# A change to a kernel

A Trainium2 kernel in raw Bass for eight cores. Each change is traced through the code before it is run; then its result is given, and at the end why.

## The inputs

From the reference program:

~~~python
kernel_name = 'mk_conv_seq_d4_conv_nhwc256_r4_e3513c'
~~~

The reference program's inputs, by name, type and shape, before any split over the cores:

~~~text
x: float32 [8, 56, 56, 64]
L0_conv_w_theta: float32 [64, 32]
L0_conv_b_theta: float32 [32]
L0_conv_w_phi: float32 [64, 32]
L0_conv_b_phi: float32 [32]
L0_conv_w_g: float32 [64, 32]
L0_conv_b_g: float32 [32]
L0_conv_w_out: float32 [32, 64]
L0_conv_b_out: float32 [64]
L1_conv_Wq: float32 [64, 64]
L1_conv_Wk: float32 [64, 64]
L1_conv_Wv1: float32 [64, 64]
L1_conv_Wv2: float32 [64, 64]
L1_conv_Wo: float32 [64, 64]
L1_conv_W1: float32 [64, 128]
L1_conv_b1: float32 [128]
L1_conv_W2: float32 [128, 64]
L1_conv_b2: float32 [64]
L1_conv_g_agg: float32 [64]
L1_conv_be_agg: float32 [64]
L1_conv_g_out: float32 [64]
L1_conv_be_out: float32 [64]
L2_conv_wqkv1: float32 [384, 64]
L2_conv_a1: float32 [1, 16]
L2_conv_g1: float32 [64]
L2_conv_b1: float32 [64]
L2_conv_wqkv2: float32 [384, 64]
L2_conv_a2: float32 [1, 16]
L2_conv_g2: float32 [64]
L2_conv_b2: float32 [64]
L2_conv_wqkv3: float32 [384, 64]
L2_conv_a3: float32 [1, 16]
L2_conv_g3: float32 [64]
L2_conv_b3: float32 [64]
L2_conv_wqkv4: float32 [384, 64]
L2_conv_a4: float32 [1, 16]
L2_conv_g4: float32 [64]
L2_conv_b4: float32 [64]
L2_conv_proj_w: float32 [64, 320]
L2_conv_proj_b: float32 [64]
L2_conv_gp: float32 [64]
L2_conv_bp: float32 [64]
L2_conv_edge_skel: int32 [2, 49]
L2_conv_edge_cay: int32 [2, 120]
L3_conv_w1: float32 [2, 8, 8, 8]
L3_conv_b1: float32 [2, 8, 8]
L3_conv_w2: float32 [2, 8, 8, 8]
L3_conv_b2: float32 [2, 8, 8]
~~~

## The kernel

This version passes the check below. Parts that the changes do not touch are left out, as marked.

~~~python
from contextlib import ExitStack
import numpy as np
import concourse.bass as bass
from concourse import mybir
F32 = mybir.dt.float32
BF16 = mybir.dt.bfloat16
ALU = mybir.AluOpType
ACT = mybir.ActivationFunctionType
AX = mybir.AxisListType
CORES = 8
B, H, W, C = 1, 56, 56, 64
N = H * W
P = 128
def on_chip(nc, ctx, signals, stage):
    def buffer(name, shape, dt=F32):
        return ctx.enter_context(nc.sbuf_tensor(f"{stage}_{name}", shape, dt))
    def semaphore(name):
        return signals.enter_context(nc.semaphore(f"{stage}_{name}"))
    return buffer, semaphore, ctx.enter_context(nc.psum_tensor(f"{stage}_banks", [P, 8, 512], F32))
def shifted(ap, offset, dims):
    return bass.AP(ap.tensor, ap.offset + offset, [list(ap.ap[0])] + [list(d) for d in dims])
def wait_for(engine, signal, value):
    if value > 0:
        engine.wait_ge(signal, value)
X_FIRST = 8
X_PARTS = (2, 4)
def load_rows(queue, dst, x, first, rest):
    ROW, NT = 64, H // 2
    pixel = lambda u, t, rows, tiles: bass.AP(x.tensor, x.offset + (2 * t + u) * W * C, [[C, rows], [2 * W * C, tiles], [1, C]])
    for u in range(2):
        queue.dma_start(dst[ROW * u:ROW * u + ROW, 0:X_FIRST, :], pixel(u, 0, ROW, X_FIRST)).then_inc(first, 16)
    queue.dma_start(dst[0:ROW, X_FIRST:NT, :], pixel(0, X_FIRST, ROW, NT - X_FIRST)).then_inc(rest, 16)
# ... lines 33 to 40 stand in the diff
    ROW = 64
    NQ = 8 * W
    QC = N // NQ
    PER = NQ // TT
    KT = [P] * (N // P) + [N % P]
# ... lines 46 to 79 stand in the diff
    def emptied(n):
        e = OWNER[JOBS[n][0]]
        return e, sum(OWNER[what] == e for what, _ in JOBS[:n + 1])
# ... lines 83 to 89 stand in the diff
        projected = [sb("theta", [P, N]), sb("phi", [P, N])]
        less, ones_b = sb("less", [LESS, N], BF16), sb("ones_b", [LESS, P], BF16)
        g = sb("g", [P, NK, A])
        part, nmax, left = sb("part", [TT, PER, QC]), sb("nmax", [TT, PER]), sb("left", [TT, 2, PER])
        nmax_cols = sb("nmax_cols", [TT, PER, 2, D], BF16)
        probs = sb("probs", [P, 4, NQ])
        warm = sb("warm", [P, 512], BF16)
        y = sb("y", [64 + A, 2, PER * 2, ROW])
        rec = sb("rec", [P, NT])
# ... lines 99 to 105 stand in the diff
        score_mm, probs_ready, pv_done = sem("score_mm"), sem("probs_ready"), sem("pv_done")
# ... lines 107 to 115 stand in the diff
            load_later(sp)
        @block.tensor
        def _(pe):
            on_bank = {}
            def free(bank):
                if bank in on_bank:
                    e, count = emptied(on_bank[bank])
                    pe.wait_ge(out_of[e], count)
            def side_job(n):
                what, m = JOBS[n]
                bank = ps[:, BANK[n], :]
                free(BANK[n])
                on_bank[BANK[n]] = n
                if what == "T" and m == 0:
                    pe.wait_ge(ident_in, 16)
                    pe.wait_ge(x_first, 16 * X_PARTS[0])
                if what == "T" and m == X_FIRST // PER:
                    pe.wait_ge(x_rest, 16 * X_PARTS[1])
                if what == "T":
                    for k in range(PER):
                        mm = pe.transpose(bank[0:C, k * P:(k + 1) * P], x_in[:, m * PER + k, :], ident[:, :])
# ... lines 137 to 151 stand in the diff
                    c, kc, t = m
                    pe.wait_ge(act_out, max(emptied(AT["P", (THETA, c)])[1], emptied(AT["P", (PHI, kc)])[1]))
                    r, q = D * GROUP[n], c * NQ + t * TT
                    mm = pe.matmul(bank[0:TT, 0:NQ], projected[THETA][r:r + D, q:q + TT], projected[PHI][r:r + D, kc * NQ:(kc + 1) * NQ], start=True, stop=True)
                if what == "R":
                    pe.wait_ge(nmax_ready, m + 1)
                    if m == 0:
                        pe.wait_ge(cleared, CLEARED)
                        pe.wait_ge(ident_b_made, 1)
                    for t in range(PER):
                        mm = pe.matmul(bank[0:LESS, t * TT:(t + 1) * TT], nmax_cols[:, t, :, :].rearrange("q r d -> q (r d)")[:, 0:LESS], ident_b[0:TT, 0:TT], start=True, stop=True)
                if what == "Y":
                    pe.wait_ge(y_ready, m + 1)
                    for k in range(PER):
                        mm = pe.matmul(bank[:, k * (C + 1):(k + 1) * (C + 1)], y[:, m % 2, 2 * k:2 * k + 2, :].rearrange("p r w -> p (r w)"), wo[:, :], start=True, stop=True)
                mm.then_inc(side_mm, 1)
            def at_of(c, m):
                return ps[0:KT[m], S_BANKS[tile_of(c, m) % 3], 0:NQ]
            def scores(n):
                c, u = n // PAIRS, n % PAIRS
                cols = slice(c * NQ, (c + 1) * NQ)
                if u == 0:
                    pe.wait_ge(act_out, emptied(AT["P", (THETA, c)])[1])
                if n == 0:
                    pe.wait_ge(act_out, emptied(AT["P", (PHI, QC - 1)])[1])
                for m in pair(u):
                    i = tile_of(c, m)
                    if i < 3:
                        free(S_BANKS[i])
                    else:
                        pe.wait_ge(probs_ready, i - 2)
                    r = D * (m % 2)
                    pe.matmul(at_of(c, m), projected[PHI][r:r + D, m * P:m * P + KT[m]], projected[THETA][r:r + D, cols], start=True, stop=False)
            def less_maxima(n):
                c, u = n // PAIRS, n % PAIRS
                if u == 0:
                    pe.wait_ge(act_out, emptied(AT["R", c])[1])
                for m in pair(u):
                    r = D * (m % 2)
                    pe.matmul(at_of(c, m), ones_b[r:r + PIECES, 0:KT[m]], less[r:r + PIECES, c * NQ:(c + 1) * NQ], start=False, stop=True).then_inc(score_mm, 1)
            def values(n):
# ... lines 193 to 199 stand in the diff
                    pe.wait_ge(y_ready, c - 1)
                for m in pair(u):
# ... lines 202 to 214 stand in the diff
                jobs = list(range(at, at + len(beside[n])))
                at += len(jobs)
                if n + 1 < UNITS:
                    scores(n + 1)
                for j in jobs[:2]:
                    side_job(j)
                if n + 1 < UNITS:
                    less_maxima(n + 1)
                if n < UNITS:
                    values(n)
                for j in jobs[2:]:
                    side_job(j)
# ... lines 227 to 242 stand in the diff
                if what in "TPGR":
                    act.wait_ge(side_mm, n + 1)
                if what == "T":
                    act.activation(xT[0:C, m * NQ:(m + 1) * NQ].rearrange("p (r w) -> p r w", w=W),
                                   bank[0:C, :].rearrange("p (r w) -> p r w", w=ROW)[:, :, 0:W], ACT.Copy).then_inc(act_out, 1)
                if what == "P":
                    which, c = m
# ... lines 250 to 260 stand in the diff
            for n in range(UNITS + 1):
                if n < UNITS:
                    c, u = n // PAIRS, n % PAIRS
                    for m in pair(u):
                        i = tile_of(c, m)
                        act.wait_ge(score_mm, i + 1)
                        if i >= 4:
                            act.wait_ge(pv_done, unit_of(i - 4) + 1)
                        act.activation(probs[0:KT[m], i % 4, :], ps[0:KT[m], S_BANKS[i % 3], 0:NQ], ACT.Exp).then_inc(probs_ready, 1)
                if n:
                    for _ in beside[n - 1]:
                        side_job(at)
                        at += 1
            for _ in beside[UNITS]:
                side_job(at)
                at += 1
# ... lines 277 to 291 stand in the diff
                what, m = JOBS[n]
                if what == "A":
                    c, kc, t = m
                    dve.wait_ge(side_mm, n + 1)
                    dve.tensor_reduce(part[:, t, kc:kc + 1], ps[0:TT, BANK[n], 0:NQ], AX.X, ALU.max).then_inc(dve_out, 1)
                    if (kc, t) == (QC - 1, PER - 1):
                        dve.wait_ge(dve_out, emptied(n)[1])
                        maxima(c)
                if what == "Y":
                    tokens_out(m, n)
            def maxima(c):
                STEPS = 5
                dve.tensor_reduce(nmax[:, :], part[:, :, :], AX.X, ALU.max, negate=True).then_inc(nmax_step, 1)
                rest = nmax[:, :]
                for n in range(PIECES):
                    dve.wait_ge(nmax_step, c * STEPS + 2 * n + 1)
                    ins = dve.tensor_copy(nmax_cols[:, :, :, n], rest.unsqueeze(2).broadcast_to([TT, PER, 2]))
                    if n == PIECES - 1:
                        ins.then_inc(nmax_ready, 1)
                        break
                    ins.then_inc(nmax_step, 1)
                    dve.wait_ge(nmax_step, c * STEPS + 2 * n + 2)
                    dve.tensor_tensor(left[:, n, :], rest, nmax_cols[:, :, 0, n], ALU.subtract).then_inc(nmax_step, 1)
                    rest = left[:, n, :]
            def sums_out(c):
                dve.wait_ge(pv_done, (c + 1) * PAIRS)
                for r in (0, 64):
                    ins = dve.tensor_copy(y[r:r + A, c % 2, :, 0:W], ps[r:r + A, 6 + c % 2, 0:NQ].rearrange("p (r w) -> p r w", w=W))
                ins.then_inc(y_ready, 1)
            def tokens_out(c, n):
                pt = ps[:, BANK[n], 0:PER * (C + 1)].rearrange("p (k a) -> p k a", a=C + 1)
                ts = slice(c * PER, (c + 1) * PER)
# ... lines 324 to 326 left out
                dve.tensor_tensor(o[:, ts, :], pt[:, :, 0:C], rec[:, ts].unsqueeze(2).broadcast_to([P, PER, C]), ALU.mult).then_inc(dve_out, 1)
                dve.wait_ge(dve_out, emptied(n)[1])
                dve.tensor_tensor(o[:, ts, :], o[:, ts, :], x_in[:, ts, :], ALU.add).then_inc(out_ready, 1)
            for n in range(len(early)):
                side_job(n)
            at = len(early)
            for n in range(UNITS + 1):
                if n == (QC - 1) * PAIRS + 4:
                    make_later(dve)
                if n and n % PAIRS == 0:
                    sums_out(n // PAIRS - 1)
                for _ in beside[n]:
                    side_job(at)
                    at += 1
        @block.gpsimd
        def _(pool):
            pool.memset(xT[C:C + 1, :], 1.0).then_inc(ones_made, 1)
            pool.wait_ge(ones_made, 1)
            clear_later(pool)
def triangle_stage(nc, signals, tokens, turned_or_nodes, k):
    HEADS, DK = 8, 8
    HH = HEADS // 2
    ROW = 64
    TT = 2 * ROW
# ... lines 351 to 355 left out
    GR = 4
    IIS = H // GR
    UI = 8
    NU = H // UI
# ... lines 360 to 362 left out
    UNITS = 2 * NU
    T_PER = -(-H // 4 // NU)
    PREP_BANKS = (0, 1, 6, 7)
    S_BANKS = (2, 3, 4, 5)
# ... lines 367 to 369 left out
    GT = T2 // 2
# ... lines 371 to 374 left out
    ident, smask, qmask, wk, wq, wv, wo, w1, w2, b1c, rows, ones = (k[n] for n in ("ident", "smask", "qmask", "wk", "wq", "wv", "wo", "w1", "w2", "b1c", "rows", "ones"))
    with ExitStack() as ctx:
        sb, sem, ps = on_chip(nc, ctx, signals, "tri")
        x_t = tokens
        third = turned_or_nodes
        xT = third[0:C, :]
        S = sb("S", [P, HH + 1, JP, W])
# ... lines 382 to 397 left out
        A = [S[:, HH - p, 0:IIS, :].rearrange("p j l -> p (j l)") for p in range(HH)]
# ... lines 399 to 404 left out
        pads_cleared, v1s_cleared, woz_made = sem("pads_cleared"), sem("v1s_cleared"), sem("woz_made")
        prep_mm, prep_act, prep_dve = sem("prep_mm"), sem("prep_act"), sem("prep_dve")
        s_mm, s_act, s_dve = sem("s_mm"), sem("s_act"), sem("s_dve")
        mx_done, sub_done, exp_done = sem("mx_done"), sem("sub_done"), sem("exp_done")
        t_mm, t_out, v1s_done = sem("t_mm"), sem("t_out"), sem("v1s_done")
        dve_unit, pool_unit, dve_used, pool_used = sem("dve_unit"), sem("pool_unit"), sem("dve_used"), sem("pool_used")
        sum_mm, rsum_done, pair_done = sem("sum_mm"), sem("rsum_done"), sem("pair_done")
        wo_mm, wo_out, y_mm, ln = sem("wo_mm"), sem("wo_out"), sem("y_mm"), sem("ln")
        centred, squared, var_ready, log_ready, rstd_ready = (sem(n) for n in ("centred", "squared", "var_ready", "log_ready", "rstd_ready"))
        h_ready, hT_mm, hT_out, hid_mm, hid_out, f_mm, out_ready = (sem(n) for n in (
# ... lines 415 to 418 left out
        PREP = [("T", c) for c in range(NC)] + [(what, c) for c in range(NC) for what in "KQ"] + [("V1", c) for c in range(NC)] + [("V2", c) for c in range(NC)]
# ... lines 420 to 440 left out
        def _(pe):
            def emptied(n):
                e, count = prepared(n)
                pe.wait_ge(prep_by[e], count)
            def prepare(n):
                what, c = PREP[n]
# ... lines 447 to 468 left out
            for j in range(H):
                n = j // 2
                if j % 2 == 0 and n >= len(S_BANKS):
                    e, count = s_emptied(n - len(S_BANKS))
                    pe.wait_ge(s_by[e], count)
# ... lines 474 to 490 left out
            for e in ("act", "dve"):
                pe.wait_ge(s_by[e], S_BY.count(e))
# ... lines 493 to 573 left out
        def keys_queries(engine, e):
            for what, c in PREP:
                if what in "KQ" and PREP_BY[what](c) == e:
# ... lines 577 to 579 left out
                    for m in range(HH if what == "K" else 2):
                        if what == "K":
                            ins = scaled_copy(engine, e, km[:, slot(m), cols], pt, smask[:, m:m + 1])
                        else:
                            ins = scaled_copy(engine, e, qT[:, m, cols], pt, qmask[:, m:m + 1])
                    ins.then_inc(prep_by[e], 1)
        def scores_out(engine, e):
            for n in range(H // 2):
                if S_BY[n] == e:
# ... lines 589 to 591 left out
                    ins = engine.activation(to, src, ACT.Copy) if e == "act" else engine.tensor_copy(to, src)
                    ins.then_inc(s_by[e], 1)
        @block.scalar
        def _(act):
# ... lines 596 to 599 left out
            for c in range(NC):
                act.activation(xT[:, c * CH:(c + 1) * CH].rearrange("p (r w) -> p r w", w=W),
                               taken(("T", c))[0:C, :].rearrange("p (r w) -> p r w", w=ROW)[:, :, 0:W], ACT.Copy).then_inc(prep_act, 1)
            keys_queries(act, "act")
            scores_out(act, "act")
            for c in range(NC):
                act.activation(v1p[:, 8 * c:8 * c + 8, :], taken(("V1", c)).rearrange("p (k c) -> p k c", c=C), ACT.Copy).then_inc(prep_act, 1)
# ... lines 607 to 611 left out
            for c in range(NC):
                pt = taken(("V2", c))
                for d2 in range(2):
                    src = pt[64 * d2:64 * d2 + 64, :].rearrange("p (l h q d) -> p h q l d", l=8, h=HEADS, d=2)
                    for h2_ in range(2):
                        hs = slice(4 * h2_, 4 * h2_ + 4)
                        ins = act.activation(v2s[64 * d2:64 * d2 + 64, hs, :, 8 * c:8 * c + 8].rearrange("p h q l -> p (h q) l"),
                                             src[:, hs, :, :, d2].rearrange("p h q l -> p (h q) l"), ACT.Copy)
                ins.then_inc(prep_act, 1)
            act.wait_ge(v1s_cleared, 1)
            for p in range(HH):
                for tj in range(H // 4):
                    act.wait_ge(t_mm, p * (H // 4) + tj + 1)
                    for s in (1, 0):
                        ins = act.activation(turned(p, s)[:, :, 4 * tj:4 * tj + 4],
                                             ps[:, tj % 2, :].rearrange("p (l s n) -> p s n l", l=4, s=2)[:, s], ACT.Copy)
                    ins.then_inc(t_out, 1)
                for s in (1, 0):
# ... lines 630 to 632 left out
                    for d2 in range(2):
                        r0 = 64 * d2
                        ins = act.activation(shifted(v1s[s][r0:r0 + 64, 0, 0, :], s * DK + d2, [[4 * DK * (s + 1), H], [DK * (s + 1) + 2, 4]]),
                                             shifted(v1p[r0:r0 + 64, 0, :], (s * HH + p) * DK + d2, [[C, H], [2, 4]]), ACT.Copy)
                    ins.then_inc(v1s_done, 1)
                if p + 1 < HH:
                    exponentials(p + 1)
            for n in range(4):
                hf, gp = n // 2, n % 2
                act.wait_ge(wo_mm, n + 1)
                for m in range(2):
                    ins = act.activation(shifted(yT[0:C, :], (2 * gp + m + hf * (IIS // 2) * GR) * ROW, [[GR * ROW, IIS // 2], [1, W]]),
                                         ps[64 * m:64 * m + C, n % 2, 0:HC].rearrange("p (i l) -> p i l", l=W), ACT.Copy)
                ins.then_inc(wo_out, 1)
# ... lines 647 to 659 left out
            for h_ in range(2):
# ... lines 661 to 665 left out
                for c in cs:
                    a, b = FT[c]
                    act.wait_ge(hT_mm, c + 1)
                    act.activation(hT[0:C, a * TT:b * TT], ps[0:C, c % 2, 0:(b - a) * TT], ACT.Copy).then_inc(hT_out, 1)
# ... lines 670 to 681 left out
        def _(pool):
# ... lines 683 to 699 left out
            for g in range(GR):
                pool.tensor_copy(woz[32 * g:32 * g + 32, g, :, :], wo[32 * g:32 * g + 32, :, :]).then_inc(woz_made, 1)
        @block.vector
        def _(dve):
            def maxima(p):
                dve.tensor_reduce(mx[:, p % 2, :], S[:, slot(p), 0:H, :].rearrange("q j l -> q l j"), AX.X, ALU.max).then_inc(mx_done, 1)
            def less_maxima(p):
                dve.wait_ge(mx_done, p + 1)
                dve.tensor_tensor(S[:, slot(p), 0:H, :], S[:, slot(p), 0:H, :], mx[:, p % 2, :].unsqueeze(1).broadcast_to([P, H, W]), ALU.subtract).then_inc(sub_done, 1)
# ... lines 709 to 719 left out
            for e in ("act", "dve"):
                dve.wait_ge(s_by[e], S_BY.count(e))
# ... lines 722 to 744 left out
            def step(ins):
                nonlocal steps
                ins.then_inc(ln, 1)
                steps += 1
            def spread(src, dst, half_):
# ... lines 750 to 755 left out
                dve.tensor_tensor(dst[:, ts, :], src[:, ts, :], stat[:, 1, ts].unsqueeze(2).broadcast_to([P, T2, C]), ALU.add).then_inc(centred, 1)
# ... lines 757 to 802 left out
def triangle_constants(nc, ctx, signals, a, nodes):
    DK, HH, GR = 8, 4, 4
    SCALE = 1.0 / float(DK) ** 0.5
    buffer = lambda name, shape: ctx.enter_context(nc.sbuf_tensor(f"tri_{name}", shape, F32))
    sem = lambda name: signals.enter_context(nc.semaphore(f"tri_{name}"))
# ... lines 808 to 813 left out
    loaded, cleared, made = sem("loaded"), sem("cleared"), sem("made")
    w = lambda name: a["L1_conv_" + name]
    CLEARED = 5
    LOADS = 4 + 6 + 2 * GR + 3 + 2 * 2
    def load(queue):
        n = 0
        queue.wait_ge(cleared, CLEARED)
# ... lines 821 to 834 left out
    def clear(pool):
        for n, (dst, value) in enumerate(((k["mask"][:, :], 0.0), (wide[:, :, :], 0.0), (k["rows"][:, :, :], 0.0), (k["wo"][:, :, :], 0.0), (nodes, 0.0))):
            pool.memset(dst, value).then_inc(cleared, 1)
            pool.wait_ge(cleared, n + 1)
    def make(dve):
        dve.memset(k["ones"][:, :, :], 0.0).then_inc(made, 1)
        dve.wait_ge(made, 1)
# ... lines 842 to 844 left out
        dve.tensor_tensor(k["smask"][:, :], k["mask"][:, 0:HH], k["mask"][:, HH:2 * HH], ALU.add).then_inc(made, 1)
        dve.tensor_reduce(k["qmask"][:, :], k["mask"][:, :].rearrange("p (s h) -> p s h", s=2), AX.X, ALU.add)
        dve.wait_ge(made, 2)
        dve.tensor_scalar(k["smask"][:, :], k["smask"][:, :], SCALE, None, ALU.mult)
    return k, load, clear, make
def graph_stage(nc, signals, nodes, tokens, ident, k_):
    L = 4
    HEADS, DH = 8, 8
    EPS = 1e-5
    STREAMS = 2
# ... lines 855 to 862 left out
    GT = 7
    NG = T2 // GT
    PAIRS = T2 // 2
# ... lines 866 to 887 left out
    LK = STREAMS * L
    with ExitStack() as ctx:
        sb, sem, ps = on_chip(nc, ctx, signals, "gat")
        wqk_, wvp_, wlast, ablk, rows, half, one, gat, scat = (k_[n] for n in ("wqk", "wvp", "wlast", "ablk", "rows", "half", "one", "gather", "scatter"))
        xa = nodes.rearrange("p (k n t c) -> p k n t c", k=STREAMS, n=2, c=C)
        X, acc = xa[:, :, 0], xa[:, :, 1]
        xT = sb("xT", [P, STREAMS, PAIRS, P])
# ... lines 895 to 907 left out
        cleared = sem("cleared")
        spare_rows_zero = sem("spare_rows_zero")
        x_new = sem("x_new")
        xg_mm, xg_out, z_mm, az_done, expz_done, lnz_done, z_done, s_mm = (sem(n) for n in ("xg_mm", "xg_out", "z_mm", "az_done", "expz_done", "lnz_done", "z_done", "s_mm"))
        smax_done, s_sub, s_exp = sem("smax_done"), sem("s_sub"), sem("s_exp")
        turn_mm, proj_mm, xT_out, v2_out, acc_done = (sem(n) for n in ("turn_mm", "proj_mm", "xT_out", "v2_out", "acc_done"))
        st_mm, st_out, sig_mm, sig_done, v2g_mm, msg_done, agg_mm, agg_done = (
            sem(n) for n in ("st_mm", "st_out", "sig_mm", "sig_done", "v2g_mm", "msg_done", "agg_mm", "agg_done"))
        ln, root, sq_done, cent, var_ready, rstd_ready, normed, gained = (
            sem(n) for n in ("ln", "root", "sq_done", "cent", "var_ready", "rstd_ready", "normed", "gained"))
# ... lines 918 to 922 left out
        def _(pe):
# ... lines 924 to 949 left out
            def front(l, k):
# ... lines 951 to 988 left out
                if l == 0 and k == 0:
                    wait(cleared, NCLEAR)
                    pe.matmul(ps[:, 6, :], ident[:, :], msg[:, :, :, :].rearrange("p b t c -> p (b t c)")[:, 0:512], start=True, stop=True).then_inc(spare_rows_zero, 1)
# ... lines 992 to 1056 left out
        def _(act):
            act.wait_ge(cleared, NCLEAR)
            act.preload_act_table_set("natural_log_exp_and_others")
            def nodes_by_channels(l, k):
                for j in range(NT_):
                    act.wait_ge(turn_mm, xt_base(l, k) + j + 1)
                    act.activation(xT[:, k, 4 * j:min(4 * j + 4, PAIRS), :], ps[:, TURN_BANKS[j % len(TURN_BANKS)], 0:P * min(4, PAIRS - 4 * j)].rearrange("p (m n) -> p m n", n=P), ACT.Copy).then_inc(xT_out, 1)
            def scores_by_edge(l, k):
# ... lines 1065 to 1067 left out
                for j, (s_, t0, nt, nq) in enumerate(TURNS[l]):
                    act.wait_ge(st_mm, turned + j + 1)
                    act.activation(shifted(sT[0:E[l], k, 0, 0, :], (4 * s_ * TJ[g] + t0) * 16, [[8, 2 * nt], [TJ[g] * 16, nq], [1, HEADS]]),
                                   ps[0:E[l], 7, 0:2 * nt * P].rearrange("p (m g h) -> p m g h", g=4, h=32)[:, :, 0:nq, 0:HEADS], ACT.Copy).then_inc(st_out, 1)
            def front(l, k):
# ... lines 1073 to 1100 left out
                for j in range(NP_):
                    act.wait_ge(acc_done, (l * STREAMS + k) * NP_ + j + 1)
                    act.activation(v2[:, k, 2 * j:2 * j + 2, :], ps[:, Z_BANKS[j % ZB], 0:384].rearrange("p (m n) -> p m n", n=192)[:, :, 2 * C:3 * C], ACT.Copy).then_inc(v2_out, 1)
# ... lines 1104 to 1128 left out
        def _(pool):
            def row(n):
                return rows[:, n, :].unsqueeze(1).broadcast_to([P, T2, C])
            def layer_norm_end(n, k, gain):
                beside = k and n < LK - 1
# ... lines 1134 to 1146 left out
        def _(dve):
            clear = lambda ap, v=0.0: dve.memset(ap, v).then_inc(cleared, 1)
            clear(sT[:, :, :, :, :])
            clear(msg[:, :, :, :])
            dve.wait_ge(cleared, NCLEAR)
# ... lines 1152 to 1154 left out
            def front(l, k):
# ... lines 1156 to 1166 left out
                def less_maxima(s_):
# ... lines 1168 to 1172 left out
                    dve.tensor_tensor(se[:, k, s_, 0:CW[l]].rearrange("p (m e) -> p m e", e=E[l]), pt,
                                      smax[:, k, s_, 0:m].unsqueeze(2).broadcast_to([P, m, E[l]]), ALU.subtract).then_inc(s_sub, 1)
# ... lines 1175 to 1216 left out
            def step(ins):
                nonlocal steps
                ins.then_inc(ln, 1)
# ... lines 1220 to 1238 left out
            def back(l, k):
# ... lines 1240 to 1253 left out
                def sums_out(gr):
                    dve.wait_ge(agg_mm, lk * 2 * NG + 2 * gr + 2)
                    r = rs[:, GT * HEADS * gr:GT * HEADS * (gr + 1)].unsqueeze(2).broadcast_to([P, GT * HEADS, DH])
                    ins = dve.tensor_tensor(y[:, GT * gr:GT * gr + GT, :].rearrange("p t (h d) -> p (t h) d", d=DH),
                                            ps[:, 4 + gr % 2, 0:GT * C].rearrange("p (n d) -> p n d", d=DH), r, ALU.mult)
                    ins.then_inc(agg_done, 1)
# ... lines 1260 to 1286 left out
            for k in range(STREAMS):
# ... lines 1288 to 1294 left out
                dve.tensor_tensor(y[:, :, :], acc[:, k, :, :], rows[:, 2 * L, :].unsqueeze(1).broadcast_to([P, T2, C]), ALU.add).then_inc(ln, 1)
# ... lines 1296 to 1302 left out
def graph_constants(nc, ctx, signals, a):
    L, BETA, J = 4, 0.8, W + 7
# ... lines 1305 to 1307 left out
    buffer = lambda name, shape, dt=F32: ctx.enter_context(nc.sbuf_tensor(f"gat_{name}", shape, dt))
    sem = lambda name: signals.enter_context(nc.semaphore(f"gat_{name}"))
# ... lines 1310 to 1312 left out
    loaded, cleared, chained = sem("loaded"), sem("loads_cleared"), sem("chained")
    CLEARED, LOADS = 10, 2 * L + 3 + 4 + 5 + 2 + 4
    def later(ctx):
        buffer = lambda name, shape, dt=F32: ctx.enter_context(nc.sbuf_tensor(f"gat_{name}", shape, dt))
# ... lines 1317 to 1320 left out
        def load(queue):
            queue.wait_ge(cleared, CLEARED)
# ... lines 1323 to 1335 left out
        def clear(pool):
            flat = [(k["wvp"][:, :, :, :], 0.0), (k["wlast"][:, :, :], 0.0), (ecol_i[:, :], 0), (k["half"][:, :], -0.5), (k["one"][:, :], 1.0), (k["scatter"][:, :, :], 0.0)]
            flat += [(k["gather"][g][d][:, :], 0.0) for g in range(2) for d in range(2)]
            for n, (dst, value) in enumerate(flat):
                pool.memset(dst, value).then_inc(cleared, 1)
                pool.wait_ge(cleared, n + 1)
        def make(dve):
            dve.wait_ge(loaded, 16 * LOADS)
            dve.wait_ge(cleared, CLEARED)
            steps = 0
            def step(ins):
                nonlocal steps
                ins.then_inc(chained, 1)
# ... lines 1349 to 1369 left out
def fourier_constants(nc, ctx, signals, a):
    D = 2 * C
    buffer = lambda name, shape: ctx.enter_context(nc.sbuf_tensor(f"fft_{name}", shape, F32))
    sem = lambda name: signals.enter_context(nc.semaphore(f"fft_{name}"))
    k = {"tab": buffer("tab", [P, sum(n for _, n in DFT_PARTS)]), "w": [buffer("w1", [P, D]), buffer("w2", [P, D])], "b": [buffer("b1", [P, 1]), buffer("b2", [P, 1])]}
    loaded, cleared = sem("loaded"), sem("rows_cleared")
    LOADS = 5
    def later(tokens):
# ... lines 1378 to 1381 left out
        def clear(pool):
            pool.memset(tokens[:, H // 2:, :], 0.0).then_inc(cleared, 1)
            pool.wait_ge(cleared, 1)
# ... lines 1385 to 1390 left out
def fourier_stage(nc, signals, x, ident, k, out):
    LAMBDA = 0.01
    T, ROW = 32, 64
# ... lines 1394 to 1398 left out
    GT = 7
# ... lines 1400 to 1412 left out
    with ExitStack() as ctx:
        sb, sem, ps = on_chip(nc, ctx, signals, "fft")
        Z = sb("Z", [P, C, KW])
        S = sb("S", [P, KW, KH])
# ... lines 1417 to 1422 left out
        cleared, mm_done, stored = sem("cleared"), sem("mm_done"), sem("stored")
        out_by = {e: sem(f"{e}_out") for e in ("act", "dve")}
        clipped, shrunk = sem("clipped"), sem("shrunk")
# ... lines 1426 to 1428 left out
        def _(sp):
# ... lines 1430 to 1437 left out
        def _(pe):
            def bank(name, j):
# ... lines 1440 to 1448 left out
            for j in range(4):
                at = bank("along_w", j)
                for m in range(16):
                    for u in range(2):
                        rows = slice(ROW * u, ROW * u + W)
# ... lines 1454 to 1463 left out
            for name, before, src, w in (("dense1", "along_h", S[:, :, :].rearrange("p a b -> p (a b)"), wd[0]), ("dense2", "dense1", S1[:, :], wd[1])):
                done(before)
                for j in range(2):
                    cols = slice(HALF[0] * j, HALF[0] * j + HALF[j])
                    pe.matmul(bank(name, j)[:, 0:HALF[j]], w[:, :], src[:, cols], start=True, stop=True).then_inc(mm_done, 1)
            pe.wait_ge(shrunk, 2)
            for j in range(4):
                at = bank("turn", j)
                for kw in range(8 * j, min(8 * j + 8, KW)):
                    for lo in (LO, HI):
                        mm = pe.matmul(at[lo:lo + KH, (kw - 8 * j) * C:(kw - 8 * j + 1) * C], S2[lo:lo + C, kw, :], ident[lo:lo + C, lo:lo + C], start=True, stop=True)
                mm.then_inc(mm_done, 1)
            done("turn")
            pe.wait_ge(cleared, 2)
            for j in range(8):
                at = bank("back_h", j)
# ... lines 1480 to 1484 left out
            for j in range(LAST):
                at = bank("back_w", j)
# ... lines 1487 to 1490 left out
        def copies(engine, e, copy):
            for name, j in [(name, j) for name, count in STAGE for j in range(count)]:
# ... lines 1493 to 1499 left out
                if name == "along_w":
                    copy(Z[lo:lo + 2 * T, 16 * j:16 * j + 16, :], at[lo:lo + 2 * T, 0:16 * KW].rearrange("p (c n) -> p c n", n=KW))
                if name == "along_h":
                    copy(S[:, KWS[0] * j:KWS[0] * j + KWS[j], :], at[:, 0:KWS[j] * KH].rearrange("p (a b) -> p a b", b=KH))
                if name == "turn":
                    m = min(8, KW - 8 * j)
                    if j == 0:
                        engine.wait_ge(cleared, 2)
# ... lines 1508 to 1525 left out
        def _(act):
            copies(act, "act", lambda to, src: act.activation(to, src, ACT.Copy).then_inc(out_by["act"], 1))
        @block.vector
        def _(dve):
            copies(dve, "dve", lambda to, src: dve.tensor_copy(to, src).then_inc(out_by["dve"], 1))
        @block.gpsimd
        def _(pool):
            pool.memset(turned[:, :, :], 0.0).then_inc(cleared, 1)
            pool.wait_ge(cleared, 1)
            pool.memset(V[:, :, :], 0.0).then_inc(cleared, 1)
def dft_tables():
    kw, kh = np.arange(KW), np.arange(H - KH, H)
    h_in = np.concatenate([np.arange(u, H, 2) for u in range(2)])
    def wave(rows, cols):
        turn = 2.0 * np.pi * (np.outer(rows, cols) % W) / W
        s = np.sin(turn)
        return np.cos(turn) / np.sqrt(W), np.where(np.abs(s) < 1e-12, 0.0, s) / np.sqrt(W)
    def by_32(m):
        padded = np.zeros((64, m.shape[1]))
        padded[0:H // 2], padded[32:32 + H // 2] = m[0:H // 2], m[H // 2:]
        return padded
    c1, s1 = wave(np.arange(W), kw)
    c2, s2 = wave(h_in, kh)
    both = np.where((kw == 0) | (kw == W // 2), 1.0, 2.0)[:, None]
    upper = {"w_real": c1, "w_imag": -s1, "h_real": by_32(c2), "h_imag": by_32(-s2), "back_h_real": c2.T, "back_h_imag": s2.T, "back_w": both * c1.T}
    lower = {"w_real": c1, "w_imag": -s1, "h_real": by_32(s2), "h_imag": by_32(c2), "back_h_real": -s2.T, "back_h_imag": c2.T, "back_w": -both * s1.T}
    table = np.zeros((P, sum(n for _, n in DFT_PARTS)), np.float32)
    at = 0
    for name, n in DFT_PARTS:
        for first, parts in ((0, upper), (64, lower)):
            m = parts[name]
            table[first:first + m.shape[0], at:at + m.shape[1]] = m
        at += n
    return table
def conv_sequence(nc, a, out):
    with ExitStack() as signals, ExitStack() as ctx:
        buffer = lambda name, shape: ctx.enter_context(nc.sbuf_tensor(name, shape, F32))
        ident = buffer("ident", [P, P])
        tokens = buffer("tokens", [P, 32, C])
        nodes = buffer("nodes", [P, 2 * C * H // 2])
        tri, *tri_later = triangle_constants(nc, ctx, signals, a, nodes[:, :])
        gat, gat_later = graph_constants(nc, ctx, signals, a)
        fft, fft_later = fourier_constants(nc, ctx, signals, a)
        rows = tokens[:, 0:H // 2, :]
        def later(ctx):
            loads, clears, makes = zip(tri_later, gat_later(ctx), fft_later(tokens))
            def each(fs):
                def all_of(engine):
                    for f in fs:
# ... lines 1575 to 1587 stand in the diff
        w = a.pop(f"L2_conv_wqkv{l + 1}").reshape(8, 48, C)
        q, k, v1, v2 = (w[:, s].reshape(-1, C) for s in (slice(0, 16), slice(16, 32), slice(32, 40), slice(40, 48)))
        wqk.append(np.concatenate([q.T, k.T], 0))
        wvp.append(np.concatenate([v1.T, proj[:, C * l:C * (l + 1)].T, v2.T], 1))
        acols.append(np.tile(a.pop(f"L2_conv_a{l + 1}")[0], 8))
    wvp.append(np.concatenate([proj[:, 4 * C:].T, np.zeros((C, 2 * C), np.float32)], 1))
    a["graph_wqk"], a["graph_wvp"], a["graph_a"] = np.stack(wqk), np.stack(wvp), np.stack(acols, 1)
    for n in (1, 2):
        w = a.pop(f"L3_conv_w{n}")
        m = np.zeros((2, 8, 8, 2, 8, 8), np.float32)
        for k in range(8):
            for r in range(2):
                for s in range(2):
                    m[r, k, :, s, k, :] = w[(r + s) % 2, k]
        a[f"fourier_w{n}"], a[f"fourier_b{n}"] = m.reshape(2 * C, 2 * C), a.pop(f"L3_conv_b{n}").reshape(2 * C, 1)
    a["dft"] = dft_tables()
    a["identity"] = np.eye(P, dtype=np.float32)
    a["row_of"] = (np.arange(P) % 64).astype(np.float32)[:, None]
    a["iota_row"] = np.tile(np.arange(64, dtype=np.float32), (P, 1))
    a["head_mask"] = np.kron(np.eye(8, dtype=np.float32), np.ones((8, 1), np.float32))
    a["head_mask16"] = np.kron(np.eye(8, 32, dtype=np.float32), np.ones((16, 1), np.float32))
    return a
def kernel(**inputs):
    import concourse.bacc as _bacc
    from concourse.bass_utils import run_bass_kernel_spmd as _run
    nc = _bacc.Bacc("TRN2", target_bir_lowering=False, num_devices=1)
    x = np.ascontiguousarray(inputs["x"])
    arrays, args = {}, {}
    for name, v in laid_out(inputs).items():
        v = np.ascontiguousarray(v[0:1] if name == "x" else v)
        arrays[f"in_{name}_dram"] = v
        args[name] = nc.dram_tensor(f"in_{name}_dram", v.shape, mybir.dt.from_np(v.dtype), kind="ExternalInput").ap()
# ... lines 1620 to 1622 left out
    return np.concatenate([r.results[core]["out_0_dram"] for core in range(CORES)], axis=0)
~~~

## The check

Each version is built for the chip and then run in the instruction-level simulator with its race detector on. The run must end, and the outputs must be finite and agree with the reference within bounds. A version can fail by a data race, a semaphore race, a deadlock, NaN or inf, wrong values, a read of memory that it has not written, or a refusal by the build. The simulator fills memory that was never written with NaN and refuses most reads of bytes that still belong to an earlier tile.

## Change 1, to the kernel above

~~~diff
--- before.py
+++ after.py
@@ -33,8 +33,8 @@
     queue.dma_start(dst[ROW:2 * ROW, X_FIRST:NT - 1, :], pixel(1, X_FIRST, ROW, NT - 1 - X_FIRST)).then_inc(rest, 16)
     queue.dma_start(dst[ROW:ROW + W, NT - 1:NT, :], pixel(1, NT - 1, W, 1)).then_inc(rest, 16)
     queue.dma_start(dst[ROW + W:2 * ROW, NT - 1:NT, :], pixel(0, 0, ROW - W, 1)).then_inc(rest, 16)
-def nonlocal_stage(nc, signals, x, w_theta, b_theta, w_phi, b_phi, w_g, b_g, w_out, b_out, identity, ident, tokens, later):
-    D = w_theta.shape[1]
+def nonlocal_stage(nc, signals, x, w_both, w_g, w_out, identity, ident, tokens, later):
+    D = w_both.shape[2]
     A = D + 1
     TT = 2 * W
     NT = N // TT
@@ -46,34 +46,35 @@
     NK = len(KT)
     PAIRS = (NK + 1) // 2
     UNITS = QC * PAIRS
-    G = 15
+    G_PARTS = [range(0, 7), range(7, 14), range(14, 20), range(20, NK)]
     PIECES = 3
     LESS = D + PIECES
     pair = lambda u: range(2 * u, min(2 * u + 2, NK))
     THETA, PHI = 0, 1
+    AHEAD = 4
     early = [("T", 0), ("T", 1), ("P", (THETA, 0)), ("P", (PHI, 0))]
     for c in range(1, QC):
         early += [("T", c + 1)] * (c + 1 < QC) + [("P", (PHI, c))] + [("A", (0, c - 1, t)) for t in range(PER)]
-    early += [("A", (0, QC - 1, t)) for t in range(PER)] + [("P", (THETA, 1)), ("G", 0), ("G", 1), ("R", 0)]
+        early += [("G", c // 2 - 1)] * (c % 2 == 0) + [("P", (THETA, 1))] * (c == 3)
+    early += [("A", (0, QC - 1, t)) for t in range(PER)] + [("A", (1, kc, t)) for kc in range(AHEAD) for t in range(PER)] + [("G", 3), ("R", 0)]
     beside = [[] for _ in range(UNITS + 1)]
     for c in range(QC):
         first = c * PAIRS
         if c + 1 < QC:
-            beside[first + PAIRS - 2].append(("R", c + 1))
+            beside[first + PAIRS - 3].append(("R", c + 1))
         if c + 2 < QC:
-            beside[first + PAIRS // 2].append(("P", (THETA, c + 2)))
+            beside[first + 2].append(("P", (THETA, c + 2)))
         beside[min(first + PAIRS + 2, UNITS)].append(("Y", c))
-    ahead, PAIRS_AHEAD = [("A", (c, kc, t)) for c in range(1, QC) for kc in range(QC) for t in range(PER)], QC * PER // 2
-    given = 0
+    ahead = [("A", (c, kc, t)) for c in range(1, QC) for kc in range(QC) for t in range(PER)][AHEAD * PER:]
     for n in range(UNITS):
-        upto = min(2 * (-(-PAIRS_AHEAD * (n + 4) // PAIRS)), given + 4, len(ahead))
-        beside[n] = ahead[given:upto] + beside[n]
-        given = max(given, upto)
+        beside[n] = ahead[2 * n:2 * n + 2] + beside[n]
+    assert 2 * UNITS >= len(ahead)
     JOBS = early + [job for jobs in beside for job in jobs]
     AT = {job: n for n, job in enumerate(JOBS)}
     OWNER = {"T": "act", "P": "act", "G": "act", "A": "dve", "R": "act", "Y": "dve"}
     S_BANKS, SIDE_BANKS = (0, 1, 2), (3, 4, 5)
-    BANK = [n % 8 if n < len(early) else SIDE_BANKS[(n - len(early)) % 3] for n in range(len(JOBS))]
+    R_BANK = 5
+    BANK = [R_BANK if n == len(early) - 1 else n % 8 if n < len(early) else SIDE_BANKS[(n - len(early)) % 3] for n in range(len(JOBS))]
     GROUP = [m[2] % 4 if n < len(early) else 2 + m[2] % 2 if what == "A" else None for n, (what, m) in enumerate(JOBS) for m in [m if what == "A" else (0, 0, 0)]]
     tile_of = lambda c, m: c * NK + m
     unit_of = lambda i: i // NK * PAIRS + i % NK // 2
@@ -83,7 +84,7 @@
     with ExitStack() as ctx:
         sb, sem, ps = on_chip(nc, ctx, signals, "nl")
         ident_b = sb("ident_b", [P, P], BF16)
-        w4 = [sb("w_theta4", [C + 1, 4, D]), sb("w_phi4", [C + 1, 4, D])]
+        w8 = sb("w_both", [C + 1, 8, D])
         wg, wo = sb("wg", [C + 1, A]), sb("wo", [64 + A, C + 1])
         x_in = sb("x_in", [P, NT, C])
         xT = sb("xT", [C + 1, N])
@@ -99,7 +100,7 @@
         o = tokens
         load_later, clear_later, make_later = later(ctx)
         ident_in, w_in, wg_in, wo_in = sem("ident_in"), sem("w_in"), sem("wg_in"), sem("wo_in")
-        cleared, ones_made, made, ident_b_made, warm_ready = sem("cleared"), sem("ones_made"), sem("made"), sem("ident_b_made"), sem("warm_ready")
+        cleared, ones_made, ident_b_made, warm_ready = sem("cleared"), sem("ones_made"), sem("ident_b_made"), sem("warm_ready")
         x_first, x_rest = sem("x_first"), sem("x_rest")
         side_mm, act_out, dve_out = sem("side_mm"), sem("act_out"), sem("dve_out")
         nmax_step, nmax_ready = sem("nmax_step"), sem("nmax_ready")
@@ -107,9 +108,8 @@
         y_ready, rec_ready, out_ready = sem("y_ready"), sem("rec_ready"), sem("out_ready")
         out_of = {"act": act_out, "dve": dve_out}
         block = ctx.enter_context(nc.Block())
-        CLEARED = 5
-        MADE = 3
-        WARMING = 10
+        CLEARED = 3
+        WARMING, WARM_AT_P, WARM_AT_R = 10, 3, 6
         @block.sync
         def _(sp):
             load_rows(sp, x_in, x, x_first, x_rest)
@@ -137,15 +137,14 @@
                 if what == "P":
                     which, c = m
                     if m == (THETA, 0):
-                        pe.wait_ge(w_in, 16 * 4)
+                        pe.wait_ge(w_in, 16)
                         pe.wait_ge(ones_made, 1)
                     pe.wait_ge(act_out, emptied(AT["T", c])[1])
-                    mm = pe.matmul(bank[:, 0:NQ], w4[which][:, :, :].rearrange("p i d -> p (i d)"), xT[:, c * NQ:(c + 1) * NQ], start=True, stop=True)
+                    mm = pe.matmul(bank[:, 0:NQ], w8[:, 4 * which:4 * which + 4, :].rearrange("p i d -> p (i d)"), xT[:, c * NQ:(c + 1) * NQ], start=True, stop=True)
                 if what == "G":
-                    tiles = range(G) if m == 0 else range(G, NK)
-                    pe.wait_ge(wg_in, 16 * 2)
-                    pe.wait_ge(made, MADE)
-                    pe.wait_ge(act_out, emptied(AT["T", QC - 1])[1])
+                    tiles = G_PARTS[m]
+                    pe.wait_ge(wg_in, 16)
+                    pe.wait_ge(act_out, emptied(AT["T", min(2 * m + 1, QC - 1)])[1])
                     for t in tiles:
                         mm = pe.matmul(bank[0:KT[t], (t - tiles[0]) * A:(t - tiles[0] + 1) * A], xT[:, t * P:t * P + KT[t]], wg[:, :], start=True, stop=True)
                 if what == "A":
@@ -193,7 +192,7 @@
                 c, u = n // PAIRS, n % PAIRS
                 pe.wait_ge(probs_ready, tile_of(c, pair(u)[-1]) + 1)
                 if n == 0:
-                    pe.wait_ge(act_out, emptied(AT["G", 1])[1])
+                    pe.wait_ge(act_out, emptied(AT["G", len(G_PARTS) - 1])[1])
                 if u == 0 and c < 2:
                     free(6 + c)
                 if u == 0 and c >= 2:
@@ -202,13 +201,21 @@
                     r = 64 * (m % 2)
                     mm = pe.matmul(ps[r:r + A, 6 + c % 2, 0:NQ], g[0:KT[m], m, :], probs[0:KT[m], tile_of(c, m) % 4, :], start=(m < 2), stop=(m >= NK - 2))
                 mm.then_inc(pv_done, 1)
+            def warming(count):
+                for n in range(count):
+                    pe.matmul(ps[:, 7, :], warm[:, 0:P], warm[:, :], start=True, stop=True)
             pe.wait_ge(warm_ready, 1)
-            for n in range(WARMING):
-                pe.matmul(ps[:, 7, :], warm[:, 0:P], warm[:, :], start=True, stop=True)
-            for n in range(len(early)):
+            warming(WARMING)
+            for n in range(2):
                 side_job(n)
-            pe.wait_ge(wo_in, 64)
+            warming(WARM_AT_P)
+            for n in range(2, len(early) - 1):
+                side_job(n)
             scores(0)
+            free(7)
+            warming(WARM_AT_R)
+            side_job(len(early) - 1)
+            pe.wait_ge(wo_in, 16)
             less_maxima(0)
             at = len(early)
             for n in range(UNITS + 1):
@@ -227,16 +234,10 @@
         @block.scalar
         def _(act):
             act.dma_start(ident[:, :], identity).then_inc(ident_in, 16)
-            for t, w, v in ((w4[THETA], w_theta, b_theta), (w4[PHI], w_phi, b_phi)):
-                act.dma_start(t[0:C, :, :], w.unsqueeze(1).broadcast_to([C, 4, D])).then_inc(w_in, 16)
-                act.dma_start(t[C:C + 1, :, :], v.unsqueeze(0).unsqueeze(0).broadcast_to([1, 4, D])).then_inc(w_in, 16)
-            act.wait_ge(cleared, 2)
-            act.dma_start(wg[0:C, 0:D], w_g).then_inc(wg_in, 16)
-            act.dma_start(wg[C:C + 1, 0:D], b_g.unsqueeze(0)).then_inc(wg_in, 16)
-            for r in (0, 64):
-                act.dma_start(wo[r:r + D, 0:C], w_out).then_inc(wo_in, 16)
-                act.dma_start(wo[r + D:r + A, 0:C], b_out.unsqueeze(0)).then_inc(wo_in, 16)
             act.preload_act_table_set("natural_log_exp_and_others")
+            act.dma_start(w8[:, :, :], w_both).then_inc(w_in, 16)
+            act.dma_start(wg[:, :], w_g).then_inc(wg_in, 16)
+            act.dma_start(wo[:, :], w_out).then_inc(wo_in, 16)
             def side_job(n):
                 what, m = JOBS[n]
                 bank = ps[:, BANK[n], :]
@@ -250,11 +251,12 @@
                     act.activation(projected[which][:, c * NQ:(c + 1) * NQ], bank[:, 0:NQ], ACT.Copy).then_inc(act_out, 1)
                 if what == "R":
                     act.activation(less[:, m * NQ:(m + 1) * NQ], bank[0:LESS, 0:NQ], ACT.Copy).then_inc(act_out, 1)
-                if what == "G" and m == 0:
-                    act.activation(g[:, 0:G, :], bank[:, 0:G * A].rearrange("p (m a) -> p m a", a=A), ACT.Copy).then_inc(act_out, 1)
-                if what == "G" and m == 1:
-                    act.activation(g[:, G:NK - 1, :], bank[:, 0:(NK - 1 - G) * A].rearrange("p (m a) -> p m a", a=A), ACT.Copy)
-                    act.activation(g[0:KT[-1], NK - 1, :], bank[0:KT[-1], (NK - 1 - G) * A:(NK - G) * A], ACT.Copy).then_inc(act_out, 1)
+                if what == "G":
+                    full = [t for t in G_PARTS[m] if KT[t] == P]
+                    ins = act.activation(g[:, full[0]:full[-1] + 1, :], bank[:, 0:len(full) * A].rearrange("p (m a) -> p m a", a=A), ACT.Copy)
+                    if G_PARTS[m][-1] == NK - 1:
+                        ins = act.activation(g[0:KT[-1], NK - 1, :], bank[0:KT[-1], len(full) * A:(len(full) + 1) * A], ACT.Copy)
+                    ins.then_inc(act_out, 1)
             for n in range(len(early)):
                 side_job(n)
             at = len(early)
@@ -277,15 +279,10 @@
         @block.vector
         def _(dve):
             dve.memset(warm[:, :], 0.0).then_inc(warm_ready, 1)
-            dve.memset(wg[:, :], 0.0).then_inc(cleared, 1)
-            dve.memset(wo[:, :], 0.0).then_inc(cleared, 1)
             dve.memset(ones_b[:, :], 1.0).then_inc(cleared, 1)
             dve.memset(nmax_cols[:, :, :, :], 0.0).then_inc(cleared, 1)
             dve.memset(y[:, :, :, :], 1.0).then_inc(cleared, 1)
             dve.wait_ge(cleared, CLEARED)
-            dve.memset(wg[C:C + 1, D:A], 1.0).then_inc(made, 1)
-            dve.memset(wo[D:A, C:C + 1], 1.0).then_inc(made, 1)
-            dve.memset(wo[64 + D:64 + A, C:C + 1], 1.0).then_inc(made, 1)
             dve.wait_ge(ident_in, 16)
             dve.tensor_copy(ident_b[:, :], ident[:, :]).then_inc(ident_b_made, 1)
             def side_job(n):
@@ -1575,13 +1572,22 @@
                         f(engine)
                 return all_of
             return each(loads), each(clears), each(makes)
-        nonlocal_stage(nc, signals, a["x"], *[a["L0_conv_" + k] for k in ("w_theta", "b_theta", "w_phi", "b_phi", "w_g", "b_g", "w_out", "b_out")],
-                       a["identity"], ident, rows, later)
+        nonlocal_stage(nc, signals, a["x"], a["nonlocal_w_both"], a["nonlocal_w_g"], a["nonlocal_w_out"], a["identity"], ident, rows, later)
         triangle_stage(nc, signals, rows, nodes[:, :], {**tri, "ident": ident})
         graph_stage(nc, signals, nodes[:, :], rows, ident, gat)
         fourier_stage(nc, signals, tokens, ident, fft, out)
 def laid_out(inputs):
     a = {k: np.ascontiguousarray(v) for k, v in inputs.items()}
+    w = {k: a.pop("L0_conv_" + k) for k in ("w_theta", "b_theta", "w_phi", "b_phi", "w_g", "b_g", "w_out", "b_out")}
+    with_bias = lambda k: np.concatenate([w["w_" + k], w["b_" + k][None]], 0)
+    a["nonlocal_w_both"] = np.stack([with_bias(k) for k in ("theta", "phi") for _ in range(4)], 1)
+    a["nonlocal_w_g"] = np.pad(with_bias("g"), ((0, 0), (0, 1)))
+    a["nonlocal_w_g"][-1, -1] = 1.0
+    wo = np.pad(with_bias("out"), ((0, 0), (0, 1)))
+    wo[-1, -1] = 1.0
+    a["nonlocal_w_out"] = np.zeros((64 + len(wo), C + 1), np.float32)
+    for r in (0, 64):
+        a["nonlocal_w_out"][r:r + len(wo)] = wo
     proj = a.pop("L2_conv_proj_w")
     wqk, wvp, acols = [], [], []
     for l in range(4):
~~~

### Trace

1. The hunks, in order.
- Signature: `w_both, w_g, w_out` replace eight arrays, and `D = w_both.shape[2]`.
- Job tables: G is cut into four parts, 16 A jobs of c=1 move into `early`, R, P and A get new units, and R0 gets bank 5.
- Buffers: `w8` [65,8,D] replaces two `w4`.
- Semaphores: `made` is dropped and CLEARED goes from 5 to 3.
- PE side jobs: `w_in` 16, `wg_in` 16, the `w8` slice, and G waiting on a T chosen by m.
- PE prologue: warming in three places on bank 7, `scores(0)` ahead of R0, `wo_in` 16.
- ACT: three whole-tensor DMAs and a generic G copy.
- DVE: memsets of `wg` and `wo` and the corner writes removed.
- Host: packed weights in `laid_out`.

2. Sizes. N=3136, NQ=448, QC=7, TT=112, PER=4, NK=25 (24 tiles of 128 and one of 64), PAIRS=13, UNITS=91. The projection writes 128 partitions from 4·D columns, so D=32, A=33, LESS=35.

3. Host packing. `with_bias` gives [65,32]. Stacking eight of them on axis 1 gives [65,8,32], four theta then four phi, matching `4 * which:4 * which + 4`. `w_g` pads to [65,33] with a corner 1, which is what the removed memset of column D and row C produced. `w_out` is [33,65] with corner 1, placed at rows 0 and 64 of a zero [97,65] array, and `wo` is [64+33, 65]. Rows 33 to 63 are zero, so the 1.0 in `y` there adds nothing. The later rebinding of `w` comes after every use of `with_bias`. Values and shapes agree.

4. Who writes `wg`, `wo` and `w8` before the first read? Each has one DMA adding 16 on its own semaphore, and each covers the whole buffer. P waits `w_in` 16 at (THETA,0), which comes before all the PHI jobs on PE. G waits `wg_in` 16. `wo_in` 16 precedes every Y. The removed `act.wait_ge(cleared, 2)` protected memsets that are gone too. No engine writes these buffers now, so there is no unordered pair.

5. CLEARED. Three memsets remain (`ones_b`, `nmax_cols`, `y`), each adding 1. DVE and the R0 job on PE wait for 3. `less_maxima(0)` reads `ones_b` after R0 in PE order. The count closes.

6. The early list by index: T0 0, T1 1, THETA0 2, PHI0 3, T2 4, PHI1 5, A 6–9, T3 10, PHI2 11, A 12–15, G0 16, T4 17, PHI3 18, A 19–22, THETA1 23, T5 24, PHI4 25, A 26–29, G1 30, T6 31, PHI5 32, A 33–36, PHI6 37, A 38–41, G2 42, A(0,6) 43–46, A(1,0..3) 47–62, G3 63, R0 64. The length is 65.

7. Does each G have its xT columns? G0 ends at token 896 = 2·448 and waits for T1. G1 ends at 1792 = 4·448 and waits for T3. G2 ends at 2560, inside T5 (2688), and waits for T5. G3 waits for T6. The T jobs sit earlier in the list each time. Tiles 7·33=231 columns fit a bank.

8. The G copy. For m=3, `full` is 20..23, and the last tile copies columns 132:165 on 64 partitions. Only the second activation increments. ScalarE is a strict FIFO by the Trainium skill's PSUM page, and the kernel before the change signalled its last G the same way with the same two copies. `values(0)` waits for G3's count, which includes the earlier parts.

9. Banks around the prologue. Job 56 is the last on bank 0, 57 on 1, 58 on 2, 61 on 5, 62 on 6, 63 on 7. `scores(0)` frees banks 0 and 1 against 56 and 57. R0 would have been 64%8=0, on top of the open score group with its `has_written` bits. The table puts it on bank 5, where `free` waits for job 61. `less_maxima(0)` with start=False therefore finds intact partial sums. The same holds in the loop, where side jobs between scores and subtraction stay on banks 3–5.

10. Does warming disturb a live bank? Ten run before any job. Three run after T0 and T1 on banks 0 and 1, before job 7 first uses bank 7. Six run after `free(7)`, which waits for G3's evacuation. The next user of bank 7 is the values group of c=1, beginning with start=True. PE matmuls complete in program order by the skill's TensorE page. Nothing reads the warm results.

11. Handshake of R0. ACT reaches job 64 with `side_mm` 65 before any exp, and PE issues R0 without needing an exp. R0 needs `nmax_ready` 1, which DVE gives in maxima(0) after job 46. No cycle.

12. Does A(1,…) overwrite `part` while maxima(0) reads it? After its reduce, maxima(0) waits `nmax_step` 1, so the reduce has completed before job 47's reduce is issued. The slots kc 0..3 of c=1 then stay until maxima(1), because `ahead` is cut by 16 and starts at kc=4. At the end of c=1, `dve_out` is waited to the current count.

13. Loop schedule. `ahead` holds 152 jobs, two per unit, ending at unit 75; 182≥152. The last A of c' has index 28c'−17, in units 5, 19, 33, 47, 61, 75 for c'=1..6. R1..R6 sit in units 10, 23, 36, 49, 62, 75. Is R6 ahead of its A in unit 75? `ahead[2n:2n+2] + beside[n]` puts the two A first, and PE issues R6 in `jobs[2:]`. DVE can finish maxima(6) from those two A alone, so this is a stall, not a deadlock. Each R(c) is also before the last A of c+1, and maxima(c+1) starts only after a later `side_mm`, so `nmax_cols` is read before it is rewritten.

14. P placements. THETA2..6 are in units 2, 15, 28, 41, 54, and the first A of c=2..6 in units 6, 20, 34, 48, 62. ACT evacuates unit k's jobs after exp of unit k+1, whose subtraction PE issued in iteration k. The A waits are therefore satisfiable. Scores of c need THETA c at iteration 13c−1, always later.

15. Side bank reuse. From job 67 on, job n waits for job n−3. Unit 15 holds A, A, Y0, P3, and P3 reuses the bank of the first A, which is DVE's. P3 is waited for in unit 17, after exp of unit 16 is available. Unit 1's first job (67) reuses bank 5 after R0, already evacuated. In no unit does a job wait for an ACT job of the same unit. In unit 75, R6 waits only on job n−3 from an earlier unit and on DVE.

16. R(c+1) evacuation. It is in unit 13c+10, evacuated after exp 13c+11, and waited for by PE in iteration 13c+12. That exp's subtraction was issued in iteration 13c+10. Unit 75's evacuation needs exp 76, issued in iteration 75 before R6. It closes.

17. Row groups. Early A(1,…) use groups t%4, and `projected` has four replicas. Neighbouring A jobs fall on different banks. Loop pairs use groups 2 and 3 on different banks, while scores use 0 and 1 on banks 0–2. No two row tiles share a bank without an evacuation wait between them.

18. Remaining names. No printed line still uses `made`, `w4`, `G` or `MADE` in this stage; lines 324 to 326 are left out. SBUF size is unchanged: 8·32·4 bytes in both forms.

19. Weighing. The riskiest new access is R0 and the warming issued while the score groups on banks 0 and 1 are open; `R_BANK = 5` and `free(7)` close it. The tightest schedule point is R6 in unit 75, closed by the A jobs standing first. No fault was found, so the forecast is that the version passes.

Verdict before the run: it passes the check (chance of passing: 91 in 100).

### Result

The version passed the check. It also gave the right result on a Trainium2 chip.

## Why change 1 passed

A near version deadlocked:

~~~text
DeadlockException: Deadlock detected!
simulate(): machine quiescent with 30 timeline(s) still parked — deadlock:
  core 0 I-1384: parked on SemWait { wait: SyncWait { sync_type: semaphore, id: 122, ant_name: Some("nl_nmax_ready"), wait_mode: sem_ge_imm, wait_value: Some(6), wait_reg: None }, receive_overhead_ns: 29 }
  core 0 I-2179: parked on SemWait { wait: SyncWait { sync_type: semaphore, id: 118, ant_name: Some("nl_side_mm"), wait_mode: sem_ge_imm, wait_value: Some(201), wait_reg: None }, receive_overhead_ns: 8 }
[cut]
~~~

From that version to this one:

~~~diff
--- before.py
+++ after.py
@@ -52,5 +52,5 @@
     pair = lambda u: range(2 * u, min(2 * u + 2, NK))
     THETA, PHI = 0, 1
-    AHEAD = 3
+    AHEAD = 4
     early = [("T", 0), ("T", 1), ("P", (THETA, 0)), ("P", (PHI, 0))]
     for c in range(1, QC):
@@ -64,5 +64,5 @@
             beside[first + PAIRS - 3].append(("R", c + 1))
         if c + 2 < QC:
-            beside[first + PAIRS // 2].append(("P", (THETA, c + 2)))
+            beside[first + 2].append(("P", (THETA, c + 2)))
         beside[min(first + PAIRS + 2, UNITS)].append(("Y", c))
     ahead = [("A", (c, kc, t)) for c in range(1, QC) for kc in range(QC) for t in range(PER)][AHEAD * PER:]
~~~

The tightest place is the order of PE side jobs. R(c) waits `nmax_ready` for c+1, and DVE gives that only after the last A job of c, issued on the same PE queue. Each unit takes two A jobs and R(c+1) stands at `first + PAIRS - 3`, so R2 to R6 sit in units 23, 36, 49, 62 and 75.

With `AHEAD = 4` the last A of c has index 28c−17. For c=5 that is 123, unit 61, one before R5. For c=6 it is 151, unit 75, and `beside[n] = ahead[2 * n:2 * n + 2] + beside[n]` puts it ahead of R6.

With `AHEAD = 3` the index is 28c−13. For c=5 that is 127, unit 63, behind R5 in unit 62. The message shows a wait for `nl_nmax_ready` 6, which is R5. By recount R5 is job 200 there, so `nl_side_mm` 201 is likely ACT waiting for it. The cycle comes from the code and the message.

The other differing line is needed as well. The first A of c=2 moves from unit 8 to unit 6, and the old `first + PAIRS // 2` puts THETA 2 in unit 6 behind it, which would likely also lock (not run). `first + 2` puts it in unit 2.

The trace in hindsight. Step 13 decided it: it sets the last A units 5, 19, 33, 47, 61, 75 against R units 10, 23, 36, 49, 62, 75 and closes the tie in unit 75 by list order. Step 14 closes the THETA side with units 2, 15, 28, 41, 54 against first A units 6, 20, 34, 48, 62. Both recount correctly.

Step 8 leans partly on the earlier kernel signalling in the same way, and step 18 leaves lines 324 to 326 open. The pass settles for this version that banks, handshakes and values hold in the simulator; the chip run gave the right result too.

To carry over. When jobs on one in-order queue are moved between units, compute for each waiting job (here R on `nmax_ready`, A on THETA) the unit and list position of its last producer for every c, since a shift of four jobs can first bite only at c=5.
